# A change to a kernel

A Trainium2 kernel in raw Bass. Each change is traced through the code before it is run; then its result is given, and at the end why.

## The inputs

From the reference program:

~~~python
kernel_name = 'mk_gnn_resnorm_d1_gnn_r64_0eac73'
_drawn_inputs = setup_inputs
def setup_inputs(seed: int=0):
    np.random.seed(seed)
    _w = jnp.asarray
    def _rec_inputs():
        import jax
        import jax.numpy as jnp
        _gk = jax.random.key(seed)
        x = -0.000202 + 1 * jax.random.normal(jax.random.fold_in(_gk, 1), (100000, 128), jnp.float32)
        src = jax.random.randint(jax.random.fold_in(_gk, 2), (50000,), 0, 100000, jnp.int32)
        dst = jnp.minimum((100000 * jax.random.uniform(jax.random.fold_in(_gk, 3), (50000,)) ** 2.0).astype(jnp.int32), 99999)
        _o = jnp.argsort(dst, stable=True)
        src = src[_o]
        dst = dst[_o]
        return (x, src, dst)
    x, src, dst = _rec_inputs()
    def _L0_gnn_setup():
        import jax, jax.numpy as jnp
        import numpy as np
        N_NODES = 50000
        N_EDGES = 12500
        IN_CH = 128
        OUT_CH = 128
        key = jax.random.key(seed)
        k1, k2, k3, k4 = jax.random.split(key, 4)
        x = jax.random.normal(k1, (N_NODES, IN_CH), dtype=jnp.float32)
        edge_index = jax.random.randint(k2, (2, N_EDGES), 0, N_NODES, dtype=jnp.int64)
        W = jax.random.normal(k3, (OUT_CH, IN_CH), dtype=jnp.float32) / np.sqrt(IN_CH)
        b = jax.random.normal(k4, (OUT_CH,), dtype=jnp.float32) * 0.01
        agg_weight = jnp.ones((1,), dtype=jnp.float32)
        return {'x': x, 'edge_index': edge_index, 'W': W, 'b': b, 'agg_weight': agg_weight}
    _L0_gnn_all = _L0_gnn_setup()
    _L0_gnn_in = {k: v for k, v in _L0_gnn_all.items() if k in ('W', 'b', 'agg_weight')}
    del _L0_gnn_all
    return {'x': x, 'src': src, 'dst': dst, 'L0_gnn_W': _L0_gnn_in['W'], 'L0_gnn_b': _L0_gnn_in['b'], 'L0_gnn_agg_weight': _L0_gnn_in['agg_weight']}
def setup_inputs(seed=0):
    import zlib
    import numpy as np
    out = dict(_drawn_inputs(seed))
    spreads = {}
    factors = {'L0_gnn_b': 8.0}
    for name, (base, spread) in spreads.items():
        noise = np.random.default_rng([zlib.crc32(name.encode()), seed]).standard_normal(out[name].shape)
        drawn = base * np.exp(spread * noise) if base else spread * noise
        out[name] = jnp.asarray(drawn.astype(out[name].dtype))
    for name, factor in factors.items():
        out[name] = (out[name] * factor).astype(out[name].dtype)
    return out
~~~

## The kernel

This version passes the check below. Parts that the changes do not touch are left out, as marked.

~~~python
import concourse.bass as bass
from concourse import mybir
from contextlib import ExitStack
def gnn_resnorm_kernel(nc, x, src, dst, W, b, agg_weight, hi_scratch, place_scratch, out, most=128):
    f32, i32 = mybir.dt.float32, mybir.dt.int32
    bf16, f16, f32r = mybir.dt.bfloat16, mybir.dt.float16, mybir.dt.float32r
    ALU, ACT, AX = mybir.AluOpType, mybir.ActivationFunctionType, mybir.AxisListType.X
    P = 128
    N, D = x.shape
    E = src.shape[0]
    GN = 4 * P
    G = N // GN
    PL = (N - G * GN) // 4
    GA = G + 1
    SPAN_G, LISTS = 8, 17
    SPAN_N = SPAN_G * GN
    SPAN_BITS = 12
    PERIODS = -(-GA // SPAN_G)
    TAIL = 144
    FIRST = [-(-SPAN_N * k // LISTS) for k in range(LISTS + 1)]
    NB = LISTS * (PERIODS - 1) + sum(FIRST[k] < (GA - (PERIODS - 1) * SPAN_G) * GN for k in range(LISTS))
    WIN = [(FIRST[k] - TAIL) % GN for k in range(LISTS)]
    WIDTH = [FIRST[k + 1] - FIRST[k] + TAIL for k in range(LISTS)]
    SW = max(WIDTH) + max(WIDTH) % 2
    TAIL_FROM = SPAN_N - LISTS * TAIL
    CLASS = [[k for k in range(LISTS) if max(FIRST[k] - TAIL, 0) // GN == u] for u in range(SPAN_G)]
    CLASS_OF = [next(u for u in range(SPAN_G) if k in CLASS[u]) for k in range(LISTS)]
    LAST_IN = [[k for k in range(LISTS) if (FIRST[k + 1] - 1) // GN == u] for u in range(SPAN_G)]
    PARTS = []
# ... lines 30 to 36 left out
    LO = 16
    LO_BITS = 4
    HI = 56
    NS = HI * LO // 2
    C = -(-E // P)
    BC = 16
    HC = BC // 2
    B = -(-C // BC)
    CA = B * BC
    KB = 4
    BY_PE = [11] * (B - 3) + [13, BC, C - (B - 1) * BC]
    SCATTERS = C - sum(BY_PE)
    PAD = 1 << 17
    FULL = 1 << 30
    RING = 8
    R = 8
    RO = 4
    RX = 2
    XR = 1
    AHEAD = 8
    EPS = 1e-5
    assert NS > NB and 1 << SPAN_BITS == SPAN_N and 1 << LO_BITS == LO and CA <= KB * P and GN == 512 and NB <= 512 and N <= 1 << 17
    ctx = ExitStack()
    with ctx:
        def sb(name, shape, dt=f32):
            return ctx.enter_context(nc.sbuf_tensor(name, shape, dt))
        def sem(name):
            return ctx.enter_context(nc.semaphore(name))
        def at_least(eng, s, count):
            if not isinstance(count, int) or count > 0:
                eng.wait_ge(s, count)
        ones = sb("ones", [P, P])
        ident = sb("ident", [P, P])
        earlier = sb("earlier", [P, P])
# ... lines 71 to 83 left out
        part = sb("part", [P, 1])
# ... lines 85 to 95 left out
        b_acc = sb("b_acc", [P, D])
        b_row = sb("b_row", [P, 3])
        b3 = sb("b3", [P, D], bf16)
        src_rows = sb("src_rows", [P, KB, P], i32)
        dst_rows = sb("dst_rows", [P, KB, P], i32)
        e0 = sb("e0", [P, KB, P], i32)
        e1 = sb("e1", [P, KB, P], i32)
        e2 = sb("e2", [P, KB, P], i32)
        pos = sb("pos", [P, KB, P], i32)
        chunk = sb("chunk", [P, KB, P], i32)
        bucket = sb("bucket", [P, KB, P], i32)
        word1 = sb("word1", [P, KB, P], i32)
        word2 = sb("word2", [P, KB, P], i32)
        hi_rows = sb("hi_rows", [P, KB, P], bf16)
        turn = sb("turn", [P, 5, KB, P])
# ... lines 111 to 142 left out
        tab1, tab2 = turned[:, 0:NB], turned[:, NB:2 * NB]
        emp, low4 = (turned[:, i * NB:(i + 1) * NB].bitcast(i32) for i in (2, 3))
        tabi = sb("tabi", [P, NB], i32)
        tabq = sb("tabq", [P, NB], i32)
        table = sb("table", [P, NB, 2], i32)
        xg = sb("xg", [P, RX, LISTS, D])
        with ExitStack() as sorting:
            def sort_sb(name, shape, dt):
                return sorting.enter_context(nc.sbuf_tensor(name, shape, dt))
# ... lines 152 to 156 left out
            oh_t = sort_sb("oh_t", [P, RING, NB], bf16)
            oh_s1 = sort_sb("oh_s1", [P, RING, P], bf16)
            oh_s2 = sort_sb("oh_s2", [P, RING, P], bf16)
        xt = sb("xt", [P, R, 4, D])
        h = sb("h", [P, R, 4, D])
        y = sb("y", [P, R, 4, D])
        sel = sb("sel", [P, XR, LISTS, SW], bf16)
        rest = sb("rest", [P, XR, LISTS, D])
        xl = sb("xl", [P, XR, LISTS, D], bf16)
        def halves(tile, ring):
            return tile[:].rearrange("p r k d -> p (r k d)").bitcast(bf16).rearrange(
                "p (r k d two) -> p r k d two", r=ring, k=LISTS, two=2)
# ... lines 169 to 188 left out
        bank = [ctx.enter_context(nc.psum_tensor(f"bank{i}", [P, 512], f32)) for i in range(8)]
        TABLES = bank[0:2]
        PREFIX = bank[2:4]
        SORT = bank[4:6]
        SAME = bank[6:8]
        AGG, OUT, DEG = bank[0:2], bank[2:4] + bank[6:8], bank[4:6]
        pT, pM, pR, pC = (bank[i][:, 0:P] for i in range(4))
        s_fill = sem("s_fill")
# ... lines 197 to 201 left out
        s_bp = sem("s_bp")
        s_rows = sem("s_rows")
        s_hi_rows = sem("s_hi_rows")
# ... lines 205 to 217 left out
        s_mxT = sem("s_mxT")
        s_over = sem("s_over")
        s_ratio = sem("s_ratio")
        s_dec1 = sem("s_dec1")
        s_dec2 = sem("s_dec2")
        s_hrow = [sem(f"s_hrow{i}") for i in range(2)]
        s_hiT = sem("s_hiT")
        s_prefix = sem("s_prefix")
# ... lines 226 to 240 left out
        s_place = sem("s_place")
        s_clean = sem("s_clean")
        s_idx = sem("s_idx")
        s_first = [sem(f"s_first{i}") for i in range(RX)]
        s_rest = [[sem(f"s_rest{i}_{u}") for u in range(SPAN_G)] for i in range(RX)]
        s_x = [sem(f"s_x{i}") for i in range(R)]
# ... lines 247 to 256 left out
        s_h = sem("s_h")
# ... lines 258 to 280 left out
        z_store = sem("z_store")
        def lagging(first, second):
            for k in range(B):
                first(k, k % 2, lambda lo, hi, k=k: second(k - 1, 1 - k % 2, lo, hi) if k else None)
            second(B - 1, (B - 1) % 2, 0, BY_PE[B - 1])
        def part_of(k, quarter):
            if k == 0:
                return 0, 0
            cuts = (0, BY_PE[k - 1] // 4, BY_PE[k - 1] // 2, BY_PE[k - 1])
            return cuts[quarter], cuts[quarter + 1]
        def hi_of(k, i):
            return oh_hi[:, k, i // 2, :, i % 2]
        def lo_of(k, i):
            return oh_lo[:, k, i // 2, :, i % 2]
        def before_tile(k, i):
            return sum(BY_PE[:k]) + i
        def rounds(stages):
            for i in range(GA + max(lag for _, lag in stages)):
                for stage, lag in stages:
                    g = i - lag
                    if 0 <= g < GA:
                        stage(g, g % R, g // R, g // SPAN_G, g // SPAN_G % RX, g // SPAN_G // RX)
        assert R % SPAN_G == 0 and AHEAD < RX * SPAN_G and max(WIDTH) <= GN
        block = ctx.enter_context(nc.Block())
        @block.sync
        def _(sp):
            sp.wait_ge(s_fill, 2)
            full = E // (P * P)
            r = (E - full * P * P) // P
# ... lines 310 to 319 left out
            sp.dma_start(aw[:], agg_weight.rearrange("(o d) -> o d", o=1).broadcast_to([P, 1])).then_inc(s_w, 16)
            sp.wait_ge(s_hi_rows, 1)
            sp.dma_start(hi_scratch.rearrange("(k r p) -> r k p", r=P, p=P), hi_rows[:]).then_inc(s_scratch, 16)
            sp.wait_ge(s_scratch, 16)
            def load_rows(k):
                at_least(sp, s_hiT, k - 1)
                for half in range(2):
                    first = (2 * k + half) * (HC * P)
                    sp.dma_start(hi_row[half * 64:half * 64 + 64, k % 2], hi_scratch[first:first + HC * P].rearrange(
                        "(o n) -> o n", o=1).broadcast_to([64, HC * P])).then_inc(s_hrow[k % 2], 16)
# ... lines 330 to 337 left out
            sp.dma_start(spilled[:], spill_row[:, 0:NS].rearrange("o (h c) -> o h c", h=HI)).then_inc(s_spilled, 16)
            for k in range(2, B):
                load_rows(k)
            sp.wait_ge(s_scatter, 16 * SCATTERS)
            sp.dma_start(scattered[:].rearrange("p t w -> p (t w)"), blank).then_inc(s_scattered, 16)
            sp.wait_ge(s_over, 1)
            flag = sp.value_load(over[0:1, 0:1], min_val=0, max_val=1)
# ... lines 345 to 349 left out
                def pass_group(g, rows, p):
                    sp.wait_ge(z_store, g * 16 + 16)
                    sp.dma_start(h[0:p, 0], rows).then_inc(z_h, 16)
                    sp.wait_ge(z_norm, g + 1)
                    sp.dma_start(rows, h[0:p, 0]).then_inc(z_store, 16)
# ... lines 355 to 357 left out
                sp.wait_ge(z_store, G * 16 + 32)
            with sp.Else():
                sp.wait_ge(s_place, C - SCATTERS)
                def load(g, u, n, period, m, mn):
                    at_least(sp, s_h, g - R + 1)
                    if g == G:
                        sp.dma_start(xt[0:PL, u], x[G * GN:N, :].rearrange("(p j) d -> p j d", j=4)).then_inc(s_x[u], 16)
                    else:
                        sp.dma_start(xt[:, u], x[bass.ds(g * GN, GN), :].rearrange("(p j) d -> p j d", j=4)
                                     ).then_inc(s_x[u], 16)
                def store(g, u, n, period, m, mn):
                    sp.wait_ge(s_y, 4 * g + 4)
                    if g == G:
                        sp.dma_start(out[G * GN:N, :].rearrange("(p j) d -> p j d", j=4), y[0:PL, u]).then_inc(s_st[u], 16)
                    else:
                        sp.dma_start(out[bass.ds(g * GN, GN), :].rearrange("(p j) d -> p j d", j=4), y[:, u]
                                     ).then_inc(s_st[u], 16)
                rounds([(load, 0), (store, 7)])
                for u in range(R):
                    sp.wait_ge(s_st[u], 16 * len(range(u, GA, R)))
        @block.gpsimd
        def _(pool):
            nc.gpsimd.memset(src_rows[:], PAD).then_inc(s_fill, 1)
            nc.gpsimd.memset(dst_rows[:], PAD).then_inc(s_fill, 1)
            nc.gpsimd.memset(ones[:], 1.0).then_inc(s_made, 1)
            nc.gpsimd.memset(scattered[:], 0.0).then_inc(s_blank, 1)
            nc.gpsimd.iota(iota_hi[:], [[1, HI], [0, 2]], base=0, channel_multiplier=0,
                           allow_small_or_imprecise_dtypes=True).then_inc(s_const, 1)
            nc.gpsimd.iota(part[:], [[0, 1]], base=0, channel_multiplier=1,
                           allow_small_or_imprecise_dtypes=True).then_inc(s_const, 1)
            pool.wait_ge(s_made, 1)
            nc.gpsimd.affine_select(out=ident[:], in_=ones[:], compare_op=ALU.is_equal, fill=0.0, base=0,
                                    pattern=[[-1, P]], channel_multiplier=1).then_inc(s_const, 1)
            nc.gpsimd.affine_select(out=earlier[:], in_=ones[:], compare_op=ALU.is_gt, fill=0.0, base=0,
                                    pattern=[[-1, P]], channel_multiplier=1).then_inc(s_const, 1)
            nc.gpsimd.memset(half_step[:], -float(P)).then_inc(s_const, 1)
            nc.gpsimd.iota(iota_nb[:], [[1, NB]], base=0, channel_multiplier=0,
                           allow_small_or_imprecise_dtypes=True).then_inc(s_const, 1)
            nc.gpsimd.iota(iota_win[:].rearrange("p (a n) -> p a n", a=2), [[0, 2], [1, GN]], base=0, channel_multiplier=0,
                           allow_small_or_imprecise_dtypes=True).then_inc(s_const, 1)
            nc.gpsimd.memset(eps[:], EPS).then_inc(s_const, 1)
            nc.gpsimd.memset(guard[:], float(P)).then_inc(s_made, 1)
            pool.wait_ge(s_made, 2)
            nc.gpsimd.affine_select(out=guard[:], in_=guard[:], compare_op=ALU.is_equal, fill=0.0, base=-2 * NB,
                                    pattern=[[1, LO]], channel_multiplier=LO).then_inc(s_const, 1)
# ... lines 403 to 421 left out
            with pool.If(flag):
# ... lines 423 to 427 left out
                with pool.Fori(0, C) as c:
# ... lines 429 to 433 left out
                    nc.gpsimd.indirect_dma_start(
                        out=hg[:], out_offset=None, in_=out, in_offset=bass.IndirectOffsetOnAxis(ap=now_src[:], axis=0),
                        bounds_check=last_node, oob_is_err=False).then_inc(z_hg, 16)
                    pool.wait_ge(z_hnew, c + 1)
                    pool.nop(nofuse=True)
                    nc.gpsimd.indirect_dma_start(
                        out=out, out_offset=bass.IndirectOffsetOnAxis(ap=widx[:], axis=0), in_=msg[:], in_offset=None,
                        bounds_check=last_node, oob_is_err=False).then_inc(z_scat, 16)
                    pool.wait_ge(z_scat, c * 16 + 16)
                    pool.nop(nofuse=True)
            with pool.Else():
                pool.wait_ge(s_clean, 1)
                def gather(g, u, n, period, m, mn):
                    if g == 0:
                        pool.wait_ge(s_idx, 1)
                        pool.nop(nofuse=True)
                    elif g == RX * SPAN_G:
                        pool.wait_ge(s_idx, 2)
                    mine = LAST_IN[u % SPAN_G]
                    if g == GA - 1:
                        mine = [k for k in range(mine[0], LISTS) if period * LISTS + k < NB]
                    for turn, k in enumerate(mine):
                        if g >= AHEAD:
                            if turn == 0:
                                pool.wait_ge(s_sum, g - AHEAD + 1)
                            elif turn == 1:
                                at_least(pool, s_out, g - AHEAD - 1)
                            pool.nop(nofuse=True)
                        nc.gpsimd.indirect_dma_start(
                            out=xg[:, m, k], out_offset=None, in_=x,
                            in_offset=bass.IndirectOffsetOnAxis(ap=table[:, period * LISTS + k, 0:1], axis=0)
                            ).then_inc(s_rest[m][CLASS_OF[k]] if k else s_first[m], 16)
                rounds([(gather, 0)])
        @block.tensor
        def _(pe):
# ... lines 469 to 471 left out
            def turn_rows(to, rows):
                for k in range(KB):
                    last = nc.tensor.transpose(to[:, k * P:(k + 1) * P], rows[:, k, :], ident[:])
                last.then_inc(s_cols, 1)
# ... lines 476 to 496 left out
            def count(k, q, place_some):
                hot = lambda i: oh_hiT[:, q, i % HC * P:(i % HC + 1) * P]
                before = lambda i: before_now[:, q, i // HC, i % HC * LO:(i % HC + 1) * LO]
                def counted(half):
                    return PREFIX[q][half * 64:half * 64 + HI, 0:(HC + 1) * LO]
                def prefix():
                    at_least(pe, s_bnow, 2 * (k - 1))
                    for i in range(HC):
                        left = HC - i
                        for half in range(2):
                            nc.tensor.matmul(counted(half)[:, (i + 1) * LO:].rearrange("h (c l) -> h c l", l=LO),
                                             hi_of(k, half * HC + i),
                                             lo_of(k, half * HC + i).unsqueeze(1).broadcast_to([P, left, LO]),
                                             start=(i == 0), stop=False, skip_group_check=True)
# ... lines 511 to 538 left out
                def add(c):
                    pe.wait_ge(s_samec, k * 4 + (c + 1))
                    for j, i in enumerate(tiles_of(c)):
                        ranks = SORT[q][:, i * LO:(i + 1) * LO]
                        nc.tensor.matmul(ranks, hot(i), before(i), start=True, stop=False, skip_group_check=True)
                        last = nc.tensor.matmul(ranks, same_hi[:, c, j], lo_of(k, i), start=False, stop=True,
                                                skip_group_check=True)
                    return last
# ... lines 547 to 566 left out
                add(2)
                add(3).then_inc(s_q, 1)
                place_some(*part_of(k, 2))
            def place(k, q, lo, hi):
                for i in range(lo, hi):
                    no = before_tile(k, i)
                    pe.wait_ge(s_oh, 2 * no + 2)
                    pe.wait_ge(s_oh2, no + 1)
                    for w, hot in ((0, oh_s1[:, no % RING]), (1, oh_s2[:, no % RING])):
                        last = nc.tensor.matmul(TABLES[w][:, 0:NB], hot, oh_t[:, no % RING], start=(no == 0),
                                                stop=False, skip_group_check=True)
                    last.then_inc(s_place, 1)
            lagging(count, place)
            pe.wait_ge(s_samec, 4 * B)
# ... lines 581 to 583 left out
            pe.wait_ge(s_over, 1)
            flag = pe.value_load(over[0:1, 0:1], min_val=0, max_val=1)
            with pe.If(flag):
                pe.wait_ge(s_dec1, 1)
                pe.wait_ge(s_dec2, 1)
                with pe.Fori(0, C) as c:
                    pe.wait_ge(z_xg, 16 * c + 16)
                    nc.tensor.transpose(pT, xg1[:], ident[:]).then_inc(z_pT, 1)
# ... lines 592 to 595 left out
                    pe.wait_ge(z_eq, c + 1)
                    nc.tensor.matmul(pC, eq[:], msg[:], start=True, stop=True).then_inc(z_comb, 1)
            with pe.Else():
                pe.wait_ge(s_dec1, 1)
                pe.wait_ge(s_dec2, 1)
                def lists_of(g):
                    period = g // SPAN_G
                    return [((period + k // LISTS) % RX, (period + k // LISTS) % XR, k % LISTS, slice(lo, hi), slice(at, at + hi - lo))
                            for k, lo, hi, at in PARTS[g % SPAN_G] if period * LISTS + k < NB]
                def aggregate(g, u, n, period, m, mn):
                    last_group = g == GA - 1
                    q = u % 2
                    pe.wait_ge(s_lower, min(g + 2, GA) if u % SPAN_G == SPAN_G - 1 else g + 1)
                    if u % SPAN_G < SPAN_G - 1:
                        pe.wait_ge(s_sel, min(NB, LISTS * period + sum(len(c) for c in CLASS[:u % SPAN_G + 1])))
                    elif last_group:
                        pe.wait_ge(s_sel, LISTS * period + LISTS)
                    else:
                        pe.wait_ge(s_sel, LISTS * period + LISTS + 1)
                    lists = lists_of(g)
                    at_least(pe, s_aggc, g - 1)
# ... lines 617 to 651 left out
        def _(dve):
            step_no = [0]
            def after(ins):
                step_no[0] += 1
                ins.then_inc(s_bp, 1)
                dve.wait_ge(s_bp, step_no[0])
            V = nc.vector
            LSR, LSL, AND, OR, XOR = (ALU.logical_shift_right, ALU.logical_shift_left, ALU.bitwise_and,
                                      ALU.bitwise_or, ALU.bitwise_xor)
            dve.wait_ge(s_src, 48)
            V.tensor_scalar(e0[:], src_rows[:], 3, 7, AND, LSL)
            V.tensor_scalar(e1[:], src_rows[:], (1 << 18) - GN, None, AND)
            after(V.tensor_scalar(e2[:], src_rows[:], 2, P - 1, LSR, AND))
            after(V.tensor_tensor(pos[:], e0[:], e1[:], OR))
            after(V.tensor_tensor(pos[:], pos[:], e2[:], OR))
            after(V.tensor_scalar(bucket[:], pos[:], float(LISTS), None, ALU.mult))
            after(V.tensor_scalar(e0[:], bucket[:], SPAN_BITS + LO_BITS - 1, None, LSR))
            V.tensor_copy(turn[:, 1], e0[:]).then_inc(s_rows, 1)
            V.tensor_scalar(e1[:], bucket[:], SPAN_N - 1, None, AND)
            after(V.tensor_scalar(e2[:], bucket[:], SPAN_BITS, LO // 2 - 1, LSR, AND))
            after(V.tensor_scalar(e1[:], e1[:], float(TAIL_FROM), None, ALU.is_ge))
            V.scalar_tensor_tensor(turn[:, 2], e2[:], 2.0, e1[:], ALU.mult, ALU.add).then_inc(s_rows, 1)
            V.tensor_copy(hi_rows[:], e0[:]).then_inc(s_hi_rows, 1)
            dve.wait_ge(s_cols, 2)
            V.tensor_copy(hi_col[:], bank[1][:]).then_inc(s_hilo, 1)
            dve.wait_ge(s_cols, 3)
# ... lines 678 to 687 left out
            def first_hots(k):
                dve.wait_ge(s_hrow[k], 32)
                V.tensor_scalar(oh_hiT[:, k], hi_row[:, k], part_half[:], None, ALU.is_equal).then_inc(s_hiT, 1)
            dve.wait_ge(s_dst, 48)
            V.tensor_scalar(e2[:], dst_rows[:], 4, 16, LSR, LSL)
            V.tensor_scalar(upper_half[:], part[:], 64.0, -64.0, ALU.is_ge, ALU.mult)
            dve.wait_ge(s_hist, 1)
            after(V.tensor_tensor(counts[:], SORT[0][0:HI, 0:LO], guard[:], ALU.add))
            heads, tails = (counts[:].rearrange("h (c two) -> h c two", two=2)[:, :, i] for i in range(2))
            V.scalar_tensor_tensor(excess[:], heads, -float(P), tails, ALU.add, ALU.add).then_inc(s_excess, 1)
            V.tensor_scalar(word1[:], e2[:], FULL, None, OR).then_inc(s_rows, 1)
            V.tensor_scalar(chunk[:], bucket[:], SPAN_BITS, None, LSR)
            V.tensor_scalar(e0[:], pos[:], GN - 1, 16, AND, LSL)
            after(V.tensor_scalar(e1[:], dst_rows[:], 15, 25, AND, LSL))
            V.tensor_copy(turn[:, 0], chunk[:])
            after(V.tensor_scalar(e0[:], e0[:], FULL, None, OR))
            V.tensor_tensor(word2[:], e0[:], e1[:], OR).then_inc(s_rows, 1)
            V.tensor_copy(turn[:, 3], src_rows[:]).then_inc(s_rows, 1)
            V.tensor_copy(turn[:, 4], dst_rows[:]).then_inc(s_rows, 1)
            V.tensor_copy(ident_bf[:], ident[:])
            V.tensor_tensor(part_half[:], part[:], upper_half[:], ALU.add)
            after(V.tensor_scalar(row_no[:], part[:], 1.0, None, ALU.mult))
# ... lines 710 to 717 left out
            V.tensor_scalar(age_col[:], iota_nb[:, 0:P].unsqueeze(1).broadcast_to([P, 4, P]), second_part[:], row_gap[:],
                            ALU.mult, ALU.add).then_inc(s_zero, 1)
            after(V.memset(spill_row[:, 0:1], 0.0))
            dve.wait_ge(s_excess_row, 16)
# ... lines 722 to 749 left out
            def rank(k, q, hots_some):
# ... lines 751 to 776 left out
                if k < B - 1:
                    dve.wait_ge(s_slot, 2 * k + 2)
                    V.scalar_tensor_tensor(place_row[:, k], slot[:, q], float(NB), t_now[:, q], ALU.mult, ALU.add
                                           ).then_inc(s_row, 1)
            def spread(k, q, lo, hi):
                dve.wait_ge(s_slot, 2 * k + 2)
                for i in range(lo, hi):
                    no = before_tile(k, i)
                    at_least(dve, s_place, no - RING + 1)
                    V.tensor_scalar(oh_s1[:, no % RING], iota_nb[:, 0:P], slot[:, q, i:i + 1],
                                    w1_col[:, k * BC + i:k * BC + i + 1], ALU.is_equal, ALU.mult).then_inc(s_oh, 1)
                    V.tensor_scalar(oh_t[:, no % RING], iota_nb[:], t_now[:, q, i:i + 1], None, ALU.is_equal).then_inc(s_oh, 1)
            lagging(rank, spread)
            dve.wait_ge(s_over, 1)
            flag = dve.value_load(over[0:1, 0:1], min_val=0, max_val=1)
            dve.wait_ge(s_place, C - SCATTERS)
            dve.wait_ge(s_scattered, 16)
            i1, i2 = tab1.bitcast(i32), tab2.bitcast(i32)
            other1, other2 = (scattered[:, :, w].bitcast(i32) for w in range(2))
            V.tensor_tensor(i1, TABLES[0][:, 0:NB].bitcast(i32), other1, OR).then_inc(s_dec1, 1)
            dve.wait_ge(s_dec1, 1)
            dve.wait_ge(s_dec2, 1)
            def decode(lo, hi):
                c = slice(lo, hi)
                after(V.tensor_tensor(i2[:, c], i2[:, c], other2[:, c], OR))
                V.tensor_scalar(emp[:, c], i1[:, c], FULL, FULL, XOR, AND)
                V.tensor_scalar(low4[:, c], i2[:, c], 15 << 25, 25, AND, LSR)
                after(V.tensor_scalar(tabi[:, c], i1[:, c], 8191 << 16, 12, AND, LSR))
                after(V.tensor_tensor(low4[:, c], low4[:, c], tabi[:, c], OR))
                after(V.tensor_scalar(tabi[:, c], emp[:, c], 30, None, LSR))
                after(V.scalar_tensor_tensor(table[:, c, 0], tabi[:, c], part[:], low4[:, c], ALU.mult, ALU.add))
                after(V.tensor_scalar(emp[:, c], emp[:, c], 20, None, LSR))
                after(V.tensor_scalar(tabq[:, c], i2[:, c], (GN - 1) << 16, 16, AND, LSR))
                return V.tensor_tensor(table[:, c, 1], tabq[:, c], emp[:, c], OR)
            head = LISTS * RX
            decode(0, head).then_inc(s_idx, 1)
            with dve.If(flag):
                dve.wait_ge(z_init, 4)
                with dve.Fori(0, C) as c:
                    mine = src_col[:, bass.ds(c, 1)]
                    V.tensor_copy(now_dst[:], dst_idx[:, bass.ds(c, 1)]).then_inc(z_now, 1)
                    V.tensor_copy(now_src[:], src_idx[:, bass.ds(c, 1)]).then_inc(z_now, 1)
                    dve.wait_ge(z_pT, c + 1)
                    V.tensor_copy(xgT[:], pT).then_inc(z_xgT, 1)
                    V.tensor_scalar(diag[:], ident[:], mine, None, ALU.mult).then_inc(z_xgT, 1)
                    dve.wait_ge(z_msg_ps, c + 1)
                    V.tensor_tensor(msg[:], pM, baw[:], ALU.add).then_inc(z_msg, 1)
                    V.tensor_scalar(eq[:], pR, mine, None, ALU.is_equal).then_inc(z_eq, 1)
                    dve.wait_ge(z_eq, c + 1)
                    V.scalar_tensor_tensor(junk[:], eq[:], 1.0, earlier[:], ALU.mult, ALU.mult,
                                           accum_out=cnt[:]).then_inc(z_cnt, 1)
                    dve.wait_ge(z_cnt, 3 * c + 1)
                    V.tensor_scalar(skip[:], cnt[:], 1.0, float(1 << 20), ALU.min, ALU.mult).then_inc(z_cnt, 1)
                    dve.wait_ge(z_cnt, 3 * c + 2)
                    V.tensor_tensor(widx[:], skip[:], mine, ALU.add).then_inc(z_cnt, 1)
                    dve.wait_ge(z_comb, c + 1)
                    dve.wait_ge(z_hg, 16 * c + 16)
                    dve.wait_ge(z_cnt, 3 * c + 3)
                    V.tensor_tensor(msg[:], pC, hg[:], ALU.add).then_inc(z_hnew, 1)
                def layernorm(p, g):
                    dve.wait_ge(z_h, 16 * g + 16)
                    hh, qq = h[0:p, 0], xt[0:p, 0]
                    V.tensor_reduce(st[0:p, 0, :], hh, AX, ALU.add).then_inc(z_var, 1)
                    dve.wait_ge(z_var, 5 * g + 1)
                    V.tensor_scalar(st[0:p, 1, :], st[0:p, 0, :], 1.0 / D, None, ALU.mult).then_inc(z_var, 1)
                    dve.wait_ge(z_var, 5 * g + 2)
                    V.tensor_tensor(hh, hh, st[0:p, 1, :].unsqueeze(2).broadcast_to([p, 4, D]), ALU.subtract
                                    ).then_inc(z_var, 1)
                    dve.wait_ge(z_var, 5 * g + 3)
                    V.tensor_tensor(qq, hh, hh, ALU.mult).then_inc(z_sq, 1)
                    dve.wait_ge(z_sq, g + 1)
                    V.tensor_reduce(st[0:p, 2, :], qq, AX, ALU.add).then_inc(z_var, 1)
                    dve.wait_ge(z_var, 5 * g + 4)
                    V.tensor_scalar(st[0:p, 0, :], st[0:p, 2, :], 1.0 / D, EPS, ALU.mult, ALU.add).then_inc(z_var, 1)
                    dve.wait_ge(z_std, 2 * g + 1)
                    V.reciprocal(st[0:p, 2, :], st[0:p, 3, :]).then_inc(z_std, 1)
                    dve.wait_ge(z_std, 2 * g + 2)
                    V.tensor_tensor(hh, hh, st[0:p, 2, :].unsqueeze(2).broadcast_to([p, 4, D]), ALU.mult
                                    ).then_inc(z_norm, 1)
                with dve.Fori(0, G) as g:
                    layernorm(P, g)
                layernorm(PL, G)
            with dve.Else():
                decode(head, NB).then_inc(s_idx, 1)
                def select(g, u, n, period, m, mn):
                    if g == 0 or g == RX * SPAN_G:
                        dve.wait_ge(s_idx, 1 + period // RX)
                    at_least(dve, s_agg, g - (XR * SPAN_G - 2))
                    mine = [k for k in CLASS[u % SPAN_G] if period * LISTS + k < NB]
                    lists = slice(mine[0], mine[-1] + 1)
                    if u % SPAN_G == 0:
                        dve.wait_ge(s_first[m], 16 * mn + 16)
                    dve.wait_ge(s_rest[m][u % SPAN_G], 16 * mn * len([k for k in CLASS[u % SPAN_G] if k]) + 16 * len([k for k in mine if k]))
                    V.tensor_tensor(rest[:, m % XR, lists], xg[:, m, lists], top[:, m, lists, :, 1], ALU.subtract).then_inc(s_upper, 1)
                    for k in mine:
                        V.tensor_scalar(sel[:, m % XR, k, 0:WIDTH[k]], iota_win[:, WIN[k]:WIN[k] + WIDTH[k]],
                                        table[:, period * LISTS + k, 1:2], None, ALU.is_equal).then_inc(s_sel, 1)
                    dve.wait_ge(s_upper, g + 1)
                    V.tensor_tensor(xl[:, m % XR, lists], rest[:, m % XR, lists], middle[:, m % XR, lists, :, 1], ALU.subtract).then_inc(s_lower, 1)
                def add_x(g, u, n, period, m, mn):
                    dve.wait_ge(s_out, g + 1)
                    dve.wait_ge(s_x[u], 16 * n + 16)
                    at_least(dve, s_y, 4 * g - 4 * R + 4)
                    V.tensor_tensor(h[:, u].rearrange("p j d -> p (j d)"), OUT[u % RO][:],
                                    xt[:, u].rearrange("p j d -> p (j d)"), ALU.add).then_inc(s_h, 1)
                def moments(g, u, n, period, m, mn):
                    dve.wait_ge(s_h, g + 1)
                    for j in range(0, 4, 2):
                        V.bn_stats(stats[:, u, j:j + 2].rearrange("p two f -> p (two f)"),
                                   h[:, u, j:j + 2].rearrange("p two d -> p d two")).then_inc(s_stats, 1)
                def invert(g, u, n, period, m, mn):
                    if u % 2:
                        dve.wait_ge(s_std, g // 2 + 1)
                        V.reciprocal(rstd[:, u - 1:u + 1], std[:, u - 1:u + 1]).then_inc(s_rstd, 1)
                def recentre(g, u, n, period, m, mn):
                    if u % 2:
                        dve.wait_ge(s_rstd, g // 2 * 2 + 1)
                        V.scalar_tensor_tensor(shift[:, u - 1:u + 1], stats[:, u - 1:u + 1, :, 1], -1.0, rstd[:, u - 1:u + 1],
                                               ALU.mult, ALU.mult).then_inc(s_rstd, 1)
                def one(stage, g):
                    if 0 <= g < GA:
                        stage(g, g % R, g // R, g // SPAN_G, g // SPAN_G % RX, g // SPAN_G // RX)
# ... lines 899 to 909 left out
        def _(act):
# ... lines 911 to 919 left out
            def clip(k, q, scale_some):
                def before(half):
                    rows = slice(half * 64, half * 64 + HI)
                    act.wait_ge(s_prefix, 2 * k + half + 1)
                    at_least(act, s_q, k - 1)
                    nc.scalar.copy(before_now[rows, q, half], PREFIX[q][rows, 0:(HC + 1) * LO]).then_inc(s_bnow, 1)
                def same(c):
                    act.wait_ge(s_same, k * 4 + (c + 1))
                    nc.scalar.activation(same_hi[:, c].rearrange("p j e -> p (j e)"), SAME[c % 2][:], ACT.Sigmoid,
                                         bias=half_step[:], scale=float(2 * P * P)).then_inc(s_samec, 1)
# ... lines 930 to 937 left out
                scale_some(*part_of(k, 2))
            def second_word(k, q, lo, hi):
                act.wait_ge(s_ratio, 1 if k < 4 else 2)
                for i in range(lo, hi):
                    no = before_tile(k, i)
                    act.wait_ge(s_oh, 2 * no + 1)
                    at_least(act, s_place, no - RING + 1)
                    nc.scalar.activation(oh_s2[:, no % RING], oh_s1[:, no % RING], ACT.Copy, scale=ratio_col[:, k * BC + i:k * BC + i + 1]
                                         ).then_inc(s_oh2, 1)
            lagging(clip, second_word)
            act.wait_ge(s_place, C - SCATTERS)
            nc.scalar.copy(tab2, TABLES[1][:, 0:NB]).then_inc(s_dec2, 1)
            act.wait_ge(s_over, 1)
            flag = act.value_load(over[0:1, 0:1], min_val=0, max_val=1)
            with act.If(flag):
                def root(p, g):
                    act.wait_ge(z_var, 5 * g + 5)
                    nc.scalar.activation(st[0:p, 3, :], st[0:p, 0, :], ACT.Sqrt).then_inc(z_std, 1)
                with act.Fori(0, G) as g:
                    root(P, g)
                root(PL, G)
            with act.Else():
                def keep_sums(g, u, n, period, m, mn):
                    act.wait_ge(s_sum, g + 1)
                    at_least(act, s_out, g - 3)
                    nc.scalar.copy(aggT[:, u % RO], AGG[u % 2][:]).then_inc(s_aggc, 1)
                    if u % 2:
                        act.wait_ge(s_agg, g + 1)
                        nc.scalar.copy(deg[0:64, g // 2 % 2], DEG[g // 2 % 2][0:64]).then_inc(s_degc, 1)
                def spread_of(g, u, n, period, m, mn):
                    if u % 2:
                        act.wait_ge(s_stats, 2 * g + 2)
                        nc.scalar.activation(std[:, u - 1:u + 1], stats[:, u - 1:u + 1, :, 2], ACT.Sqrt, bias=eps[:],
                                             scale=1.0 / D).then_inc(s_std, 1)
                def normalise(g, u, n, period, m, mn):
                    act.wait_ge(s_rstd, g // 2 * 2 + 2)
                    at_least(act, s_st[u], 16 * n)
                    for j in range(4):
                        nc.scalar.activation(y[:, u, j], h[:, u, j], ACT.Identity, bias=shift[:, u, j:j + 1],
                                             scale=rstd[:, u, j:j + 1]).then_inc(s_y, 1)
                rounds([(keep_sums, 0), (spread_of, 3), (normalise, 5)])
_INS = ['x', 'src', 'dst', 'L0_gnn_W', 'L0_gnn_b', 'L0_gnn_agg_weight']
def kernel(**inputs):
# ... lines 981 to 986 left out
    for name in _INS:
        a = _np.ascontiguousarray(inputs[name])
        arrays[f"in_{name}"] = a
        args.append(nc.dram_tensor(f"in_{name}", a.shape, _mybir.dt.from_np(a.dtype), kind="ExternalInput").ap())
    slots = 4 * 128 * 128
    args.append(nc.dram_tensor("hi_scratch", (slots,), _mybir.dt.bfloat16, kind="Internal").ap())
    args.append(nc.dram_tensor("place_scratch", (128 * (441 + 400), 2), _mybir.dt.float32, kind="Internal").ap())
    args.append(nc.dram_tensor("out_0", inputs['x'].shape, _mybir.dt.float32, kind="ExternalOutput").ap())
# ... lines 995 to 998 left out
~~~

## The check

Each version is built for the chip and then run in the instruction-level simulator with its race detector on. The run must end, and the outputs must be finite and agree with the reference within bounds. A version can fail by a data race, a semaphore race, a deadlock, NaN or inf, wrong values, a read of memory that it has not written, or a refusal by the build. The simulator fills memory that was never written with NaN and refuses most reads of bytes that still belong to an earlier tile.

## Change 1, to the kernel above

~~~diff
--- before.py
+++ after.py
@@ -54,6 +54,7 @@
     RX = 2
     XR = 1
     AHEAD = 8
+    STORE_LAG = 7
     EPS = 1e-5
     assert NS > NB and 1 << SPAN_BITS == SPAN_N and 1 << LO_BITS == LO and CA <= KB * P and GN == 512 and NB <= 512 and N <= 1 << 17
     ctx = ExitStack()
@@ -96,14 +97,8 @@
         b_acc = sb("b_acc", [P, D])
         b_row = sb("b_row", [P, 3])
         b3 = sb("b3", [P, D], bf16)
-        src_rows = sb("src_rows", [P, KB, P], i32)
-        dst_rows = sb("dst_rows", [P, KB, P], i32)
-        e0 = sb("e0", [P, KB, P], i32)
-        e1 = sb("e1", [P, KB, P], i32)
-        e2 = sb("e2", [P, KB, P], i32)
-        pos = sb("pos", [P, KB, P], i32)
-        chunk = sb("chunk", [P, KB, P], i32)
-        bucket = sb("bucket", [P, KB, P], i32)
+        xt = sb("xt", [P, R, 4, D])
+        src_rows, dst_rows, e0, e1, e2, pos, chunk, bucket = (xt[:, u].bitcast(i32) for u in range(R))
         word1 = sb("word1", [P, KB, P], i32)
         word2 = sb("word2", [P, KB, P], i32)
         hi_rows = sb("hi_rows", [P, KB, P], bf16)
@@ -157,7 +152,6 @@
             oh_t = sort_sb("oh_t", [P, RING, NB], bf16)
             oh_s1 = sort_sb("oh_s1", [P, RING, P], bf16)
             oh_s2 = sort_sb("oh_s2", [P, RING, P], bf16)
-        xt = sb("xt", [P, R, 4, D])
         h = sb("h", [P, R, 4, D])
         y = sb("y", [P, R, 4, D])
         sel = sb("sel", [P, XR, LISTS, SW], bf16)
@@ -294,13 +288,13 @@
             return oh_lo[:, k, i // 2, :, i % 2]
         def before_tile(k, i):
             return sum(BY_PE[:k]) + i
-        def rounds(stages):
-            for i in range(GA + max(lag for _, lag in stages)):
+        def rounds(stages, first=0):
+            for i in range(first, GA + max(lag for _, lag in stages)):
                 for stage, lag in stages:
                     g = i - lag
                     if 0 <= g < GA:
                         stage(g, g % R, g // R, g // SPAN_G, g // SPAN_G % RX, g // SPAN_G // RX)
-        assert R % SPAN_G == 0 and AHEAD < RX * SPAN_G and max(WIDTH) <= GN
+        assert STORE_LAG < R and R % SPAN_G == 0 and AHEAD < RX * SPAN_G and max(WIDTH) <= GN
         block = ctx.enter_context(nc.Block())
         @block.sync
         def _(sp):
@@ -338,6 +332,15 @@
             sp.dma_start(spilled[:], spill_row[:, 0:NS].rearrange("o (h c) -> o h c", h=HI)).then_inc(s_spilled, 16)
             for k in range(2, B):
                 load_rows(k)
+            def load(g, u, n, period, m, mn):
+                at_least(sp, s_h, g - R + 1)
+                if g == G:
+                    sp.dma_start(xt[0:PL, u], x[G * GN:N, :].rearrange("(p j) d -> p j d", j=4)).then_inc(s_x[u], 16)
+                else:
+                    sp.dma_start(xt[:, u], x[bass.ds(g * GN, GN), :].rearrange("(p j) d -> p j d", j=4)
+                                 ).then_inc(s_x[u], 16)
+            for g in range(STORE_LAG):
+                load(g, g, 0, 0, 0, 0)
             sp.wait_ge(s_scatter, 16 * SCATTERS)
             sp.dma_start(scattered[:].rearrange("p t w -> p (t w)"), blank).then_inc(s_scattered, 16)
             sp.wait_ge(s_over, 1)
@@ -358,13 +361,6 @@
                 sp.wait_ge(z_store, G * 16 + 32)
             with sp.Else():
                 sp.wait_ge(s_place, C - SCATTERS)
-                def load(g, u, n, period, m, mn):
-                    at_least(sp, s_h, g - R + 1)
-                    if g == G:
-                        sp.dma_start(xt[0:PL, u], x[G * GN:N, :].rearrange("(p j) d -> p j d", j=4)).then_inc(s_x[u], 16)
-                    else:
-                        sp.dma_start(xt[:, u], x[bass.ds(g * GN, GN), :].rearrange("(p j) d -> p j d", j=4)
-                                     ).then_inc(s_x[u], 16)
                 def store(g, u, n, period, m, mn):
                     sp.wait_ge(s_y, 4 * g + 4)
                     if g == G:
@@ -372,13 +368,13 @@
                     else:
                         sp.dma_start(out[bass.ds(g * GN, GN), :].rearrange("(p j) d -> p j d", j=4), y[:, u]
                                      ).then_inc(s_st[u], 16)
-                rounds([(load, 0), (store, 7)])
+                rounds([(load, 0), (store, STORE_LAG)], STORE_LAG)
                 for u in range(R):
                     sp.wait_ge(s_st[u], 16 * len(range(u, GA, R)))
         @block.gpsimd
         def _(pool):
-            nc.gpsimd.memset(src_rows[:], PAD).then_inc(s_fill, 1)
-            nc.gpsimd.memset(dst_rows[:], PAD).then_inc(s_fill, 1)
+            nc.gpsimd.memset(src_rows, PAD).then_inc(s_fill, 1)
+            nc.gpsimd.memset(dst_rows, PAD).then_inc(s_fill, 1)
             nc.gpsimd.memset(ones[:], 1.0).then_inc(s_made, 1)
             nc.gpsimd.memset(scattered[:], 0.0).then_inc(s_blank, 1)
             nc.gpsimd.iota(iota_hi[:], [[1, HI], [0, 2]], base=0, channel_multiplier=0,
@@ -448,7 +444,7 @@
                         pool.wait_ge(s_idx, 1)
                         pool.nop(nofuse=True)
                     elif g == RX * SPAN_G:
-                        pool.wait_ge(s_idx, 2)
+                        pool.wait_ge(s_dec1, 1)
                     mine = LAST_IN[u % SPAN_G]
                     if g == GA - 1:
                         mine = [k for k in range(mine[0], LISTS) if period * LISTS + k < NB]
@@ -659,19 +655,19 @@
             LSR, LSL, AND, OR, XOR = (ALU.logical_shift_right, ALU.logical_shift_left, ALU.bitwise_and,
                                       ALU.bitwise_or, ALU.bitwise_xor)
             dve.wait_ge(s_src, 48)
-            V.tensor_scalar(e0[:], src_rows[:], 3, 7, AND, LSL)
-            V.tensor_scalar(e1[:], src_rows[:], (1 << 18) - GN, None, AND)
-            after(V.tensor_scalar(e2[:], src_rows[:], 2, P - 1, LSR, AND))
-            after(V.tensor_tensor(pos[:], e0[:], e1[:], OR))
-            after(V.tensor_tensor(pos[:], pos[:], e2[:], OR))
-            after(V.tensor_scalar(bucket[:], pos[:], float(LISTS), None, ALU.mult))
-            after(V.tensor_scalar(e0[:], bucket[:], SPAN_BITS + LO_BITS - 1, None, LSR))
-            V.tensor_copy(turn[:, 1], e0[:]).then_inc(s_rows, 1)
-            V.tensor_scalar(e1[:], bucket[:], SPAN_N - 1, None, AND)
-            after(V.tensor_scalar(e2[:], bucket[:], SPAN_BITS, LO // 2 - 1, LSR, AND))
-            after(V.tensor_scalar(e1[:], e1[:], float(TAIL_FROM), None, ALU.is_ge))
-            V.scalar_tensor_tensor(turn[:, 2], e2[:], 2.0, e1[:], ALU.mult, ALU.add).then_inc(s_rows, 1)
-            V.tensor_copy(hi_rows[:], e0[:]).then_inc(s_hi_rows, 1)
+            V.tensor_scalar(e0, src_rows, 3, 7, AND, LSL)
+            V.tensor_scalar(e1, src_rows, (1 << 18) - GN, None, AND)
+            after(V.tensor_scalar(e2, src_rows, 2, P - 1, LSR, AND))
+            after(V.tensor_tensor(pos, e0, e1, OR))
+            after(V.tensor_tensor(pos, pos, e2, OR))
+            after(V.tensor_scalar(bucket, pos, float(LISTS), None, ALU.mult))
+            after(V.tensor_scalar(e0, bucket, SPAN_BITS + LO_BITS - 1, None, LSR))
+            V.tensor_copy(turn[:, 1], e0).then_inc(s_rows, 1)
+            V.tensor_scalar(e1, bucket, SPAN_N - 1, None, AND)
+            after(V.tensor_scalar(e2, bucket, SPAN_BITS, LO // 2 - 1, LSR, AND))
+            after(V.tensor_scalar(e1, e1, float(TAIL_FROM), None, ALU.is_ge))
+            V.scalar_tensor_tensor(turn[:, 2], e2, 2.0, e1, ALU.mult, ALU.add).then_inc(s_rows, 1)
+            V.tensor_copy(hi_rows[:], e0).then_inc(s_hi_rows, 1)
             dve.wait_ge(s_cols, 2)
             V.tensor_copy(hi_col[:], bank[1][:]).then_inc(s_hilo, 1)
             dve.wait_ge(s_cols, 3)
@@ -689,21 +685,21 @@
                 dve.wait_ge(s_hrow[k], 32)
                 V.tensor_scalar(oh_hiT[:, k], hi_row[:, k], part_half[:], None, ALU.is_equal).then_inc(s_hiT, 1)
             dve.wait_ge(s_dst, 48)
-            V.tensor_scalar(e2[:], dst_rows[:], 4, 16, LSR, LSL)
+            V.tensor_scalar(e2, dst_rows, 4, 16, LSR, LSL)
             V.tensor_scalar(upper_half[:], part[:], 64.0, -64.0, ALU.is_ge, ALU.mult)
             dve.wait_ge(s_hist, 1)
             after(V.tensor_tensor(counts[:], SORT[0][0:HI, 0:LO], guard[:], ALU.add))
             heads, tails = (counts[:].rearrange("h (c two) -> h c two", two=2)[:, :, i] for i in range(2))
             V.scalar_tensor_tensor(excess[:], heads, -float(P), tails, ALU.add, ALU.add).then_inc(s_excess, 1)
-            V.tensor_scalar(word1[:], e2[:], FULL, None, OR).then_inc(s_rows, 1)
-            V.tensor_scalar(chunk[:], bucket[:], SPAN_BITS, None, LSR)
-            V.tensor_scalar(e0[:], pos[:], GN - 1, 16, AND, LSL)
-            after(V.tensor_scalar(e1[:], dst_rows[:], 15, 25, AND, LSL))
-            V.tensor_copy(turn[:, 0], chunk[:])
-            after(V.tensor_scalar(e0[:], e0[:], FULL, None, OR))
-            V.tensor_tensor(word2[:], e0[:], e1[:], OR).then_inc(s_rows, 1)
-            V.tensor_copy(turn[:, 3], src_rows[:]).then_inc(s_rows, 1)
-            V.tensor_copy(turn[:, 4], dst_rows[:]).then_inc(s_rows, 1)
+            V.tensor_scalar(word1[:], e2, FULL, None, OR).then_inc(s_rows, 1)
+            V.tensor_scalar(chunk, bucket, SPAN_BITS, None, LSR)
+            V.tensor_scalar(e0, pos, GN - 1, 16, AND, LSL)
+            after(V.tensor_scalar(e1, dst_rows, 15, 25, AND, LSL))
+            V.tensor_copy(turn[:, 0], chunk)
+            after(V.tensor_scalar(e0, e0, FULL, None, OR))
+            V.tensor_tensor(word2[:], e0, e1, OR).then_inc(s_rows, 1)
+            V.tensor_copy(turn[:, 3], src_rows).then_inc(s_rows, 1)
+            V.tensor_copy(turn[:, 4], dst_rows).then_inc(s_rows, 1)
             V.tensor_copy(ident_bf[:], ident[:])
             V.tensor_tensor(part_half[:], part[:], upper_half[:], ALU.add)
             after(V.tensor_scalar(row_no[:], part[:], 1.0, None, ALU.mult))
@@ -793,23 +789,24 @@
             dve.wait_ge(s_scattered, 16)
             i1, i2 = tab1.bitcast(i32), tab2.bitcast(i32)
             other1, other2 = (scattered[:, :, w].bitcast(i32) for w in range(2))
-            V.tensor_tensor(i1, TABLES[0][:, 0:NB].bitcast(i32), other1, OR).then_inc(s_dec1, 1)
-            dve.wait_ge(s_dec1, 1)
+            def decode_rows(c, second):
+                V.tensor_tensor(i1[:, c], TABLES[0][:, c].bitcast(i32), other1[:, c], OR)
+                after(V.tensor_tensor(i2[:, c], second[:, c], other2[:, c], OR))
+                V.tensor_scalar(emp[:, c], i1[:, c], FULL, FULL, XOR, AND)
+                V.tensor_scalar(tabi[:, c], i1[:, c], 8191 << 16, 12, AND, LSR)
+                after(V.tensor_scalar(low4[:, c], i2[:, c], 15 << 25, 25, AND, LSR))
+                V.tensor_tensor(low4[:, c], low4[:, c], tabi[:, c], OR)
+                after(V.tensor_scalar(tabq[:, c], emp[:, c], 30, None, LSR))
+                return V.scalar_tensor_tensor(table[:, c, 0], tabq[:, c], part[:], low4[:, c], ALU.mult, ALU.add)
+            def decode_nodes(c):
+                V.tensor_scalar(emp[:, c], emp[:, c], 20, None, LSR)
+                after(V.tensor_scalar(tabi[:, c], i2[:, c], (GN - 1) << 16, 16, AND, LSR))
+                return V.tensor_tensor(table[:, c, 1], tabi[:, c], emp[:, c], OR)
+            head, others = slice(0, LISTS * RX), slice(LISTS * RX, NB)
+            decode_rows(head, TABLES[1][:, 0:NB].bitcast(i32)).then_inc(s_idx, 1)
             dve.wait_ge(s_dec2, 1)
-            def decode(lo, hi):
-                c = slice(lo, hi)
-                after(V.tensor_tensor(i2[:, c], i2[:, c], other2[:, c], OR))
-                V.tensor_scalar(emp[:, c], i1[:, c], FULL, FULL, XOR, AND)
-                V.tensor_scalar(low4[:, c], i2[:, c], 15 << 25, 25, AND, LSR)
-                after(V.tensor_scalar(tabi[:, c], i1[:, c], 8191 << 16, 12, AND, LSR))
-                after(V.tensor_tensor(low4[:, c], low4[:, c], tabi[:, c], OR))
-                after(V.tensor_scalar(tabi[:, c], emp[:, c], 30, None, LSR))
-                after(V.scalar_tensor_tensor(table[:, c, 0], tabi[:, c], part[:], low4[:, c], ALU.mult, ALU.add))
-                after(V.tensor_scalar(emp[:, c], emp[:, c], 20, None, LSR))
-                after(V.tensor_scalar(tabq[:, c], i2[:, c], (GN - 1) << 16, 16, AND, LSR))
-                return V.tensor_tensor(table[:, c, 1], tabq[:, c], emp[:, c], OR)
-            head = LISTS * RX
-            decode(0, head).then_inc(s_idx, 1)
+            decode_rows(others, i2).then_inc(s_dec1, 1)
+            after(decode_nodes(head))
             with dve.If(flag):
                 dve.wait_ge(z_init, 4)
                 with dve.Fori(0, C) as c:
@@ -853,14 +850,14 @@
                     dve.wait_ge(z_std, 2 * g + 2)
                     V.tensor_tensor(hh, hh, st[0:p, 2, :].unsqueeze(2).broadcast_to([p, 4, D]), ALU.mult
                                     ).then_inc(z_norm, 1)
+                for u in range(STORE_LAG):
+                    dve.wait_ge(s_x[u], 16)
                 with dve.Fori(0, G) as g:
                     layernorm(P, g)
                 layernorm(PL, G)
             with dve.Else():
-                decode(head, NB).then_inc(s_idx, 1)
+                after(decode_nodes(others))
                 def select(g, u, n, period, m, mn):
-                    if g == 0 or g == RX * SPAN_G:
-                        dve.wait_ge(s_idx, 1 + period // RX)
                     at_least(dve, s_agg, g - (XR * SPAN_G - 2))
                     mine = [k for k in CLASS[u % SPAN_G] if period * LISTS + k < NB]
                     lists = slice(mine[0], mine[-1] + 1)
~~~

### Trace

1. Hunks in order.
- `STORE_LAG = 7` replaces the literal lag.
- `xt` moves ahead of the sorting scope. `src_rows, dst_rows, e0, e1, e2, pos, chunk, bucket` become int32 views of `xt[:, 0..7]`. The old `xt` allocation goes, so `h`, `y`, `sel`, `rest`, `xl` move down.
- `rounds` gains `first`, and the assert gains `STORE_LAG < R`.
- SP: `load` moves before the `s_scatter` wait and runs for g = 0..6 there. The Else rounds start at 7.
- Pool: the memsets take views, and the wait at g = 16 becomes `s_dec1 >= 1`.
- DVE: the early code uses views. The decode is split into `decode_rows` and `decode_nodes`; `s_dec1` moves to the end of the second rows decode, `s_idx` now counts once, and `tab2`/`i2` and bank 1 are accessed earlier.
- DVE: the flag branch waits on `s_x[0..6]`, and `select` drops its `s_idx` wait.

2. Space and shapes. Each old tensor was [128, 4, 128] int32, 2048 bytes per partition, and eight of them make 16384. `xt` is 8 * 4 * 128 * 4 = 16384. The total during sorting is unchanged, and the total after sorting falls by 16384. `xt[:, u]` is [128, 4, 128], the same as [P, KB, P]. Nothing grows.

3. Can a preload overwrite a row tile still in use? C = 391, so B = 25. Before the preloads SP runs `load_rows(24)`, which does `at_least(sp, s_hiT, 23)`. `s_hiT` is raised by DVE instructions, the one in `first_hots` among them. The others lie in left-out lines, but a count of 23 needs the rank stage, which is traced after `V.tensor_copy(turn[:, 4], dst_rows)`. ScalarE and VectorE queues are strict FIFO according to the Trainium skill's PSUM page, and several `after` waits follow the last printed reads, for example the one on `row_no`. So the printed uses of slots 0..6 have finished. The input DMAs into `src_rows` and `dst_rows` are covered by the DVE waits `s_src, 48` and `s_dst, 48`, which precede those uses. Slot 7 (`bucket`) is loaded at g = 7, after SP's `s_place` wait. Left-out uses cannot be judged.

4. Do the SP loops still count correctly? The preload runs g = 0..6 with `g - 7 <= 0`, so without a wait. The Else loop starts at i = 7 with load 7 and store 0; i = 8 loads g = 8 into slot 0 after `s_h >= 1`, when `add_x(0)` has read slot 0. G = 195 and GA = 196. The last i is 202, which stores g = 195. Each g is loaded once and stored once, as `s_x[u]` at `16 * n + 16` expects. No wait here can form a cycle.

5. What covers `h`, `y`, `sel`, `rest` and `xl`, which now lie where sorting tiles lay? DVE writes follow `dve.wait_ge(s_place, C - SCATTERS)`, and ACT writes follow the same wait. The printed readers of `oh_t`, `oh_s1` and `oh_s2` end at PE, whose last matmul raises `s_place`. Those printed tiles are safe.

6. The decode starts as follows. DVE has passed `s_over`, `s_place` and `s_scattered`, and then runs `decode_rows(head, TABLES[1][:, 0:NB].bitcast(i32))`, with head = slice(0, 34).
- `V.tensor_tensor(i1[:, c], TABLES[0][:, c].bitcast(i32), other1[:, c], OR)` reads bank 0.
- `V.tensor_tensor(i2[:, c], second[:, c], other2[:, c], OR)` reads bank 1 columns 0..33 and writes `i2[:, 0:34]`. It has one PSUM input and one SBUF input, so the operands are legal.

`i2` is `tab2.bitcast(i32)`, that is `turned[:, NB:2 * NB]`, so the write covers tab2 columns 0..33.

7. Who else writes those bytes? ACT, untouched by the diff, does `act.wait_ge(s_place, C - SCATTERS)` and then `nc.scalar.copy(tab2, TABLES[1][:, 0:NB]).then_inc(s_dec2, 1)`. That writes all NB columns of `tab2`, including 0..33. Is it ordered with the DVE write? The old DVE code waited on `s_dec2` before it touched `i2`. The new code places `dve.wait_ge(s_dec2, 1)` after the whole of `decode_rows(head, ...)`. Towards ACT, the copy waits for nothing that DVE signals after its `s_place` wait: `s_oh` comes from earlier instructions and `s_bp` is waited on by DVE itself. `s_scattered` comes from SP and does not depend on ACT's copy. Both engines are released by the same `s_place` value, and the two writes to `tab2[:, 0:34]` have no path between them in either direction.

8. The reads also race. DVE's `low4[:, c]` from `i2[:, c]` runs before the `s_dec2` wait, while ACT may be writing those columns. The bank 1 read is unordered too: ACT's read and DVE's read touch the same bank and all quadrants. The Trainium skill's PSUM page counts ScalarE read against VectorE read on one bank and quadrant as a collision, with wrong data possible.

9. What are the values if nothing flagged this? If ACT's copy lands last, columns 0..33 lose the bits of `other2`, the scattered part, and `decode_nodes(head)` reads those words later. Slots filled by the scattered chunks would then decode wrongly. If ACT's copy lands first, the values are right. So the value fault depends on the schedule, while the missing order does not.

10. Remaining decode places. `emp` is read after the `after` on `low4`. `tabi` is written before that same `after` and then read. `decode_rows(others, i2)` follows `s_dec2`, so columns 34 and up are ordered. `s_dec1` is raised at the end of it, after all reads of bank 0, and PE waits on `s_dec1` and `s_dec2` before AGG reuses banks 0 and 1. The head read of bank 1 precedes that increment on DVE, so PE is safe.

11. Pool: g = 0 waits `s_idx >= 1`, raised when `table[:, 0:34, 0]` is written. Groups 0..15 use periods 0 and 1, entries 0..33. At g = 16 `s_dec1 >= 1` covers the rest. `decode_nodes` writes only word 1 of each entry, while Pool reads word 0. `select` needs no semaphore of its own, since both node decodes are closed by `after` on DVE. In the flag branch the waits on `s_x[0..6]` cover `qq = xt[0:p, 0]`.

12. The reuse of `xt`, the preloads and the new waits close on the printed lines. The head decode does not: ACT and DVE both write `tab2[:, 0:34]` after `s_place` with no semaphore between them, and both read bank 1 there. This runs on every execution, ahead of the branch, so the race detector should meet it before any output is compared. Wrong values are only a possible later consequence. The forecast is a data race.

Verdict before the run: it fails with a data race (chance of passing: 4 in 100).

### Result

The version failed with a data race.

~~~text
PsumBankConflict: PSUM bank conflict (core 0): DVE READ(bank1) and the earlier Activation READ(bank1) both use PSUM bank 1, partitions 0-31, and nothing orders them: the earlier instruction is Activation instruction #436 and engine DVE is only synchronized with Activation instructions through #435.
Prior Instruction I-18677 : ACT TensorCopy wait:S[s_place]>=278 out=[dt.float32@turn_set+417:[[2560, 128], [1, 417]]] in=[dt.float32@bank1_set:[[512, 128], [1, 417]]]  update:S[s_dec2]++1
Current Instruction I-14092 : DVE TensorTensor out=[dt.int32@turn_set+417:[[2560, 128], [1, 34]]] in=[dt.int32@bank1_set:[[512, 128], [1, 34]], dt.int32@scattered_set+1:[[834, 128], [2, 34]]] op=AluOpType.bitwise_or  update:S[s_bp]++1
~~~

## Trying a fix

Steps 7 and 8 already found this fault: Activation #436, the `s_place >= 278` copy, and the DVE head TensorTensor both read bank 1 unordered. This repair orders both engines: `s_idx`, awaited by ACT, keeps the head decode first, and the copy must then spare `tab2[:, 0:34]`.

~~~diff
--- before.py
+++ after.py
@@ -944,5 +944,6 @@
             lagging(clip, second_word)
             act.wait_ge(s_place, C - SCATTERS)
-            nc.scalar.copy(tab2, TABLES[1][:, 0:NB]).then_inc(s_dec2, 1)
+            act.wait_ge(s_idx, 1)
+            nc.scalar.copy(tab2[:, LISTS * RX:NB], TABLES[1][:, LISTS * RX:NB]).then_inc(s_dec2, 1)
             act.wait_ge(s_over, 1)
             flag = act.value_load(over[0:1, 0:1], min_val=0, max_val=1)
~~~

`s_idx` follows the head's bank 1 read and its `i2` write, so ACT's copy comes after both, and it writes only columns 34 to 416. DVE takes those after `s_dec2`. The new risk is a cycle, but the head decode needs nothing from that copy on the printed lines. Left-out users of the reused `xt` slots, or of the sorting space now under `h` and `y`, could still show a hidden race. Chance of passing: 88 in 100.

The patched version passed the check.

The run confirms that the patch cures the fault: one read of bank 1 now follows the other, and no second fault shows (simulator only, not run on a chip). The direct head decode is kept. The patch gives up the overlap of ACT's copy with the head decode, and the copy waits for all of `decode_rows(head, ...)`, past its last bank 1 read. Neither the narrower copy nor the new wait was tested alone.

## Why change 1 failed

The rule is in the Trainium skill's PSUM page, which measured a ScalarE read with a VectorE read on one bank and quadrant as a collision, even at disjoint columns. If the reads overlap on a chip, they can raise the collision error and return wrong data (not run). Before change 1, `dve.wait_ge(s_dec2, 1)` stood ahead of the decode, and DVE took `i2` from SBUF.

The trace in hindsight. The forecast was right. Steps 6 to 8 decided it, and they hold: step 8 named the pair of bank 1 reads that was reported. Recounted: B = 25, the `BY_PE` sum is 22 * 11 + 13 + 16 + 7 = 278, the head is 34 columns, GA is 196 and the last store comes at i = 202. The result settles the missing order between the two reads. It does not show the `tab2` write race or the values of step 9; in the patched version ACT's copy leaves out the head's columns of `tab2`, and DVE writes the other columns only after `s_dec2`. Step 3 rested partly on left-out rank lines. The patched version keeps the preloads and the reuse of `xt`, and its check found no fault in them.

To carry over. When a decode is changed to read a PSUM bank directly instead of another engine's copy of it, check whether that copy still runs, and whether some wait orders the copy and the new read, and likewise the copy and any write into its destination.
